# A change to a kernel

A Trainium2 kernel in raw Bass. Each change is traced through the code before it is run; then its result is given, and at the end why.

## The inputs

From the reference program:

~~~python
kernel_name = 'mk_gnn_preln_d2_gnn_r64_a4eb6a'
~~~

The reference program's inputs, by name, type and shape:

~~~text
x: float32 [100000, 64]
src: int32 [25000]
dst: int32 [25000]
edge_attr_32: float32 [25000, 32]
edge_attr_64: float32 [25000, 64]
edge_weight: float32 [25000]
node_vec: float32 [100000]
L0_gnn_mW1: float32 [160, 128]
L0_gnn_mb1: float32 [128]
L0_gnn_mW2: float32 [128, 64]
L0_gnn_mb2: float32 [64]
L0_gnn_uW1: float32 [128, 128]
L0_gnn_ub1: float32 [128]
L0_gnn_uW2: float32 [128, 64]
L0_gnn_ub2: float32 [64]
L1_gnn_W: float32 [192, 128]
L1_gnn_b: float32 [128]
L1_gnn_g1: float32 [128]
L1_gnn_b1: float32 [128]
L1_gnn_g2: float32 [64]
L1_gnn_b2: float32 [64]
~~~

## The kernel

This version passes the check below. Parts that the changes do not touch are left out, as marked.

~~~python
from contextlib import ExitStack
import concourse.bass as bass
from concourse import mybir
F32 = mybir.dt.float32
I32 = mybir.dt.int32
BF16 = mybir.dt.bfloat16
ALU = mybir.AluOpType
ACT = mybir.ActivationFunctionType
X = mybir.AxisListType.X
P = 128
D = 64
H = 128
N = 100000
E = 25000
J = 16
CHUNK = P * J
CHUNKS = -(-N // CHUNK)
NP = CHUNKS * CHUNK
GT = 4
GROUP = GT * P
GROUPS = -(-E // GROUP)
EP = GROUPS * GROUP
TILES = GROUPS * GT
DUMP = NP
ROWS = NP + GROUP + (EP - E)
EPS = 1e-5
assert GROUPS % 2 == 1 and CHUNKS % 2 == 1
def known(n):
    return isinstance(n, int)
def await_(eng, s, n):
    if not known(n) or n > 0:
        eng.wait_ge(s, n)
def build(nc, x, gat, key_cols, key_src, key_dst, ea32_t, ea64_t, edge_w, edge_w_cols, node_w, weights, out):
    agg = nc.dram_tensor("agg_table", [ROWS, D], F32, kind="Internal").ap()
    ctab = nc.dram_tensor("centred_table", [NP, D], F32, kind="Internal").ap()
    nsum = nc.dram_tensor("nsum_table", [ROWS, D], F32, kind="Internal").ap()
    chunk_rows = lambda t, g: t[bass.ds(g * CHUNK, CHUNK), :].rearrange("(p j) d -> p j d", j=J)
    ctx = ExitStack()
    with ctx:
        def sb(name, shape, dt=F32):
            return ctx.enter_context(nc.sbuf_tensor(name, shape, dt))
        def sem(name):
            return ctx.enter_context(nc.semaphore(name))
        bank = [ctx.enter_context(nc.psum_tensor(f"bank{i}", [P, 512], F32)) for i in range(8)]
        ident = sb("ident", [P, P])
        ones = sb("ones", [P, P])
        before = sb("before", [P, GROUP])
        dump_rows = sb("dump_rows", [P, GT], I32)
# ... lines 49 to 67 left out
        ew = sb("ew", [P, TILES])
        nw = sb("nw", [P, CHUNKS * J])
        wsum = sb("wsum", [P, 2])
        wsum_inv = sb("wsum_inv", [P, 2])
        m1 = sb("m1", [P, CHUNKS * J])
        r1 = sb("r1", [P, CHUNKS * J])
# ... lines 74 to 76 left out
        tmp = sb("tmp", [P, 8])
        A1 = sb("A1", [P, 1])
        B1 = sb("B1", [P, 1])
        A2 = sb("A2", [P, 2, D])
        B2 = sb("B2", [P, 2, D])
        coef = sb("coef", [P, 2])
        row_tmp = sb("row_tmp", [P, 4, D])
        kcols = sb("kcols", [P, 2, TILES], I32)
        kcolf = sb("kcolf", [P, 2, TILES])
        gidx = sb("gidx", [P, 2, 2 * GT], I32)
        krow = sb("krow", [P, 2, GROUP], I32)
        eat = sb("eat", [D, 2, GROUP])
        ewr = sb("ewr", [P, 2, GROUP])
        gx = sb("gx", [P, 2, 2 * GT, D])
        gc = sb("gc", [P, 2 * GT, D])
        gsq = sb("gsq", [P, 2 * GT, D])
        gh = sb("gh", [P, 2 * GT, D])
        gst = sb("gst", [P, 4, 2 * GT])
        ght = sb("ght", [P, GROUP])
        ghid = sb("ghid", [P, GROUP])
        gmsg = sb("gmsg", [P, GT, D])
        gtot = sb("gtot", [P, 2, GT, D])
        same = sb("same", [P, 2, GT, GROUP], BF16)
# ... lines 100 to 105 stand in the diff
        sidx = sb("sidx", [P, 2, GT], I32)
        big = sb("big", [P, EP])
        def area(i, shape=(J, D)):
            n = shape[0] * shape[1]
            return big[:, i * J * D:i * J * D + n].rearrange("p (a b) -> p a b", b=shape[1])
        zeros = area(20)
        bcj = lambda ap: ap.rearrange("p (a o) -> p a o", o=1).to_broadcast([P, ap.shape[1], D])
        bcd = lambda ap: ap.rearrange("p (a d) -> p a d", a=1).to_broadcast([P, J, D])
        chain = [sem("dve_chain"), 0]
        s_const = sem("s_const")
        s_cpool = sem("s_cpool")
        s_zero = sem("s_zero")
        s_wdve = sem("s_wdve")
        s_wpe = sem("s_wpe")
        s_cdve = sem("s_cdve")
        NLOADS = 18
        def setup_sync(sp):
            W = weights
            loads = [
                (w_msg1[:, :], W["mW1"][0:P, :]), (w_msg1e[:, :], W["mW1"][P:P + 32, :]),
                (b_msg1[:, :], W["mb1"].rearrange("(p a) -> p a", a=1)), (w_msg2[:, :], W["mW2"]),
                (b_msg2[:, :], W["mb2"].partition_broadcast(P)), (w_upd1[:, :], W["uW1"]),
                (b_upd1[:, :], W["ub1"].rearrange("(p a) -> p a", a=1)), (w_upd2[:, 0:D], W["uW2"]),
# ... lines 129 to 135 left out
            assert len(loads) == NLOADS
# ... lines 137 to 151 left out
        def setup_vector(dve):
# ... lines 153 to 156 left out
            nc.vector.memset(zeros, 0.0).then_inc(s_zero, 1)
# ... lines 158 to 172 left out
            link(nc.vector.tensor_copy(wsum[:, :], bank[0][:, 0:2]))
# ... lines 174 to 177 left out
        def setup_tensor(pe):
# ... lines 179 to 181 left out
            nc.tensor.matmul(bank[0][:, 0:2], ones[:, :], tmp[:, 1:3], start=True, stop=True).then_inc(s_wpe, 1)
        s_step = sem("s_step")
        s_gi = [sem(f"s_gi{b}") for b in range(2)]
        s_ga = [sem(f"s_ga{b}") for b in range(2)]
        s_gx = [sem(f"s_gx{b}") for b in range(2)]
        s_c = sem("s_c")
        s_sq = sem("s_sq")
        s_ss = sem("s_ss")
        s_std = sem("s_std")
        s_h = sem("s_h")
        s_tp = sem("s_tp")
        s_ht = sem("s_ht")
        s_m1 = sem("s_m1")
        s_hid = sem("s_hid")
        s_m2 = sem("s_m2")
        s_msg = sem("s_msg")
        s_hi = sem("s_hi")
        s_rest = sem("s_rest")
        s_mid = sem("s_mid")
        s_low = sem("s_low")
        s_same = sem("s_same")
        s_sidx = sem("s_sidx")
# ... lines 204 to 214 stand in the diff
                sp.dma_start(gidx[:, b, :], gat[bass.ds(g, 1), :, :].rearrange("g p c -> (g p) c")).then_inc(s_gi[b], 16)
            def load(b, g):
                await_(sp, s_same, g - 1)
# ... lines 218 to 228 stand in the diff
                             zeros.rearrange("p j d -> p (j d)")[:, 0:n]).then_inc(s, 16)
            def zero_nsum(g):
                sp.dma_start(chunk_rows(nsum, g), zeros).then_inc(s_znsum, 16)
# ... lines 232 to 252 stand in the diff
                indices(u + 1, 0, u * 2 + 2)
                load(1, u * 2 + 1)
                zero_nsum(u * 2 + 1)
            load(0, GROUPS - 1)
            zero_nsum(CHUNKS - 1)
            zero_tail(nsum, s_znsum)
        def edges0_gpsimd(pool):
            def gather(b, ks):
                for k in ks:
                    pool.indirect_dma_start(gx[:, b, k, :], None, x,
                                            bass.IndirectOffsetOnAxis(gidx[:, b, k:k + 1], 0)).then_inc(s_gx[b], 16)
            def gather_start(u, b, g):
                pool.wait_ge(s_gi[b], 16 * (u + 1))
                await_(pool, s_c, g - 1)
# ... lines 267 to 295 stand in the diff
            ch = sem("p1_chain")
            chm = sem("p1_msg_chain")
            PER = 8
            def msg(b, g):
                dve.wait_ge(s_m2, g + 1)
# ... lines 301 to 308 stand in the diff
            def low(g):
                dve.wait_ge(s_mid, g + 1)
                nc.vector.tensor_tensor(gparts[:, 0, 2, :, :], grest[:, :, :], gparts[:, 0, 1, :, :], ALU.subtract).then_inc(s_low, 1)
            def group(u, b, g):
                k = [0]
                def link(ins):
                    k[0] += 1
                    ins.then_inc(ch, 1)
                    dve.wait_ge(ch, g * PER + k[0])
                rows = gx[:, b, :, :]
                bc = lambda i: gst[:, i, :].rearrange("p (a o) -> p a o", o=1).to_broadcast([P, 2 * GT, D])
                dve.wait_ge(s_gx[b], 128 * (u + 1))
                await_(dve, s_h, g)
                link(nc.vector.reduce_sum(gst[:, 0, :], rows, X))
                link(nc.vector.tensor_scalar(gst[:, 1, :], gst[:, 0, :], 1.0 / D, None, ALU.mult))
                nc.vector.tensor_tensor(gc[:, :, :], rows, bc(1), ALU.subtract).then_inc(s_c, 1)
                dve.wait_ge(s_ga[b], 32 * (u + 1))
                await_(dve, s_m3, g - 1)
                for j in range(GT):
                    half = HALF * (j // 2)
                    ins = nc.vector.tensor_scalar(same[:, b, j, 0:HALF], krow[:, b, half:half + HALF],
                                                  kcolf[:, 0, bass.ds(g * GT + j, 1)], None, ALU.is_equal)
                ins.then_inc(s_same, 1)
# ... lines 332 to 340 left out
                link(nc.vector.reciprocal(gst[:, 0, :], gst[:, 3, :]))
                link(nc.vector.scalar_tensor_tensor(out=dumped[:, b, :], in0=cnt[:, 0, :], scalar=1.0,
                                                    in1=dump_f[:, :], op0=ALU.min, op1=ALU.mult))
                await_(dve, s_tp, g)
                nc.vector.scalar_tensor_tensor(out=gh[:, :, :], in0=gc[:, :, :], scalar=0.0, in1=bc(0),
                                               op0=ALU.max, op1=ALU.mult).then_inc(s_h, 1)
                if not known(g) or g > 0:
                    msg(1 - b, g - 1)
                    low(g - 1)
                assert k[0] == PER
            group(0, 0, 0)
            group(0, 1, 1)
            with dve.Fori(1, GROUPS // 2) as u:
                for b in range(2):
                    group(u, b, u * 2 + b)
            group(GROUPS // 2, 0, GROUPS - 1)
            msg(0, GROUPS - 1)
            low(GROUPS - 1)
        def edges0_scalar(act):
            def late(b, g):
                act.wait_ge(s_msg, g + 1)
                await_(act, s_m3, g)
# ... lines 363 to 373 stand in the diff
                act.wait_ge(s_ss, g + 1)
                nc.scalar.activation(gst[:, 3, :], gst[:, 2, :], ACT.Sqrt, bias=eps_col[:, :],
                                     scale=1.0 / D).then_inc(s_std, 1)
                if not known(g) or g > 0:
                    late(1 - b, g - 1)
# ... lines 379 to 395 stand in the diff
                pe.wait_ge(s_same, g + 1)
                await_(pe, s_tot, g)
                for i in range(GT):
                    pair = i // 2 * 2
                    for j in (pair, pair + 1):
                        for part in range(3):
                            ins = nc.tensor.matmul(bank[3][:, D * i:D * i + D],
                                                   same[:, b, j, P * (i - pair):P * (i - pair) + P],
                                                   gparts[:, 0, part, j, :], start=(j == pair and part == 0),
                                                   stop=(j == pair + 1 and part == 2))
                ins.then_inc(s_m3, 1)
            def group(u, b, g):
                pe.wait_ge(s_h, g + 1)
                for j in range(GT):
                    ins = nc.tensor.transpose(bank[0][:, P * j:P * j + P],
                                              gh[:, 2 * j:2 * j + 2, :].rearrange("p a d -> p (a d)"), ident[:, :])
                ins.then_inc(s_tp, 1)
                if not known(g) or g > 0:
                    sums(1 - b, g - 1)
                pe.wait_ge(s_ht, g + 1)
                pe.wait_ge(s_ga[b], 32 * (u + 1))
                nc.tensor.matmul(bank[1][:, :], w_msg1[:, :], ght[:, :], start=True, stop=False)
                nc.tensor.matmul(bank[1][:, :], w_msg1e[:, :], eat[0:32, b, :], start=False, stop=True).then_inc(s_m1, 1)
                pe.wait_ge(s_hid, g + 1)
                for j in range(GT):
                    ins = nc.tensor.matmul(bank[2][:, D * j:D * j + D], ghid[:, P * j:P * j + P], w_msg2[:, :],
                                           start=True, stop=True)
                ins.then_inc(s_m2, 1)
            group(0, 0, 0)
            group(0, 1, 1)
            with pe.Fori(1, GROUPS // 2) as u:
# ... lines 427 to 429 left out
            sums(0, GROUPS - 1)
# ... lines 431 to 455 left out
        ha = [area(10, (J, 2 * D)), area(12, (J, 2 * D))]
        hts = [area(14, (4, P))[:, :, :], area(15, (4, P))]
        hids = [area(16, (4, P)), area(17, (4, P))]
        nst = big[:, 18 * J * D:18 * J * D + 16 * J].rearrange("p (a j) -> p a j", j=J)
        Q = J // 4
        LAST = CHUNKS - 1
        def periods(eng, period):
            period(0, 0, 0)
            period(0, 1, 1)
            with eng.Fori(1, CHUNKS // 2 - 1) as u:
                for b in range(2):
                    period(u, b, u * 2 + b)
            for g in range(CHUNKS - 3, CHUNKS):
                period(g // 2, g % 2, g)
        def has(g):
            return not known(g) or 0 <= g <= LAST
        def nodes0_sync(sp):
            def load_x(u, b, g):
                await_(sp, s_nc, g - 1)
                sp.dma_start(xin[b], chunk_rows(x, g)).then_inc(s_nx[b], 16)
            def load_a(u, b, g):
                await_(sp, s_ntp, 4 * (g - 1))
                sp.dma_start(ha[b][:, :, D:2 * D], chunk_rows(agg, g)).then_inc(s_na[b], 16)
            def period(u, b, g):
# ... lines 480 to 484 left out
                sp.dma_start(chunk_rows(ctab, g), c1[b]).then_inc(s_nst[b], 16)
            load_x(0, 0, 0)
            load_x(0, 1, 1)
            sp.wait_ge(s_sc, 64 * GROUPS)
# ... lines 489 to 511 left out
        def nodes0_vector(dve):
            cha = sem("p2_chain_sum")
            chb = sem("p2_chain_h")
            def mean(u, b, g):
# ... lines 516 to 520 left out
                nc.vector.tensor_scalar(m1[:, bass.ds(g * J, J)], nst[:, 0, :], 1.0 / D, None, ALU.mult)
# ... lines 522 to 532 left out
            def update(u, b, g, q):
                o = bank[4 + q][:, 0:Q * (D + 1)].rearrange("p (j e) -> p j e", e=D + 1)
# ... lines 535 to 539 left out
                means = m1[:, bass.ds(g * J + Q * q, Q)]
# ... lines 541 to 548 left out
            def scale(g):
                dve.wait_ge(s_nstd1, g + 1)
                nc.vector.reciprocal(r1[:, bass.ds(g * J, J)], nst[:, 8, :])
# ... lines 552 to 575 left out
        def nodes0_scalar(act):
# ... lines 577 to 583 left out
            def turned(g, q):
                act.wait_ge(s_ntp, 4 * g + q + 1)
                nc.scalar.copy(hts[q % 2], bank[q % 2][:, :].rearrange("p (a b) -> p a b", b=P)).then_inc(s_nht, 1)
            def hidden(g, q):
                act.wait_ge(s_nm1, 4 * g + q + 1)
                nc.scalar.activation(hids[q % 2], bank[2 + q % 2][:, :].rearrange("p (a b) -> p a b", b=P), ACT.Relu,
# ... lines 590 to 626 left out
        def nodes0_tensor(pe):
            def turn(b, g, q):
                await_(pe, s_nht, 4 * g + q - 1)
                for j in range(4):
                    ins = nc.tensor.transpose(bank[q % 2][:, P * j:P * j + P], ha[b][:, 4 * q + j, :], ident[:, :])
                ins.then_inc(s_ntp, 1)
            def first(g, q):
                pe.wait_ge(s_nht, 4 * g + q + 1)
                await_(pe, s_nhid, 4 * g + q - 1)
                nc.tensor.matmul(bank[2 + q % 2][:, :], w_upd1[:, :], hts[q % 2].rearrange("p a b -> p (a b)"),
                                 start=True, stop=True).then_inc(s_nm1, 1)
            def second(g, q):
                pe.wait_ge(s_nhid, 4 * g + q + 1)
                await_(pe, s_nc1, 4 * (g - 1) + q + 1)
                for j in range(4):
                    ins = nc.tensor.matmul(bank[4 + q][:, (D + 1) * j:(D + 1) * (j + 1)], hids[q % 2][:, j, :],
# ... lines 643 to 647 left out
            def period(u, b, g):
                turn(b, g, 2)
                first(g, 1)
                second(g, 0)
                turn(b, g, 3)
                first(g, 2)
# ... lines 654 to 657 left out
                first(g, 3)
                second(g, 2)
                if has(g + 1):
                    turn(1 - b, g + 1, 1)
                    first(g + 1, 0)
                second(g, 3)
            pe.wait_ge(s_tot, GROUPS)
# ... lines 665 to 668 left out
            first(0, 0)
# ... lines 670 to 684 left out
        def edges1_sync(sp):
            def indices(u, b, g):
                await_(sp, s_ex[b], 128 * u)
                sp.dma_start(gidx[:, b, :], gat[bass.ds(g, 1), :, :].rearrange("g p c -> (g p) c")).then_inc(s_ei[b], 16)
            def load(b, g):
                await_(sp, s_em, g - 1)
                await_(sp, s_esame, g - 1)
                sp.dma_start(eat[:, b, :], ea64_t[:, bass.ds(g * GROUP, GROUP)]).then_inc(s_ea[b], 16)
                sp.dma_start(krow[:, b, :], key_src[bass.ds(g * GROUP, GROUP)].partition_broadcast(P)).then_inc(s_ea[b], 16)
                await_(sp, s_es, g - 1)
                sp.dma_start(ewr[:, b, :], edge_w[bass.ds(g * GROUP, GROUP)].partition_broadcast(P)).then_inc(s_ew[b], 16)
            indices(0, 0, 0)
            indices(0, 1, 1)
            load(0, 0)
            indices(1, 0, 2)
            load(1, 1)
            with sp.Fori(1, GROUPS // 2) as u:
                indices(u, 1, u * 2 + 1)
                load(0, u * 2)
                indices(u + 1, 0, u * 2 + 2)
                load(1, u * 2 + 1)
            load(0, GROUPS - 1)
        def edges1_gpsimd(pool):
            def gather(u, b, g):
                pool.wait_ge(s_ei[b], 16 * (u + 1))
                await_(pool, s_eh, g - 1)
                pool.sem_inc(s_step, 1)
                for k in range(2 * GT):
                    pool.indirect_dma_start(gx[:, b, k, :], None, ctab,
                                            bass.IndirectOffsetOnAxis(gidx[:, b, k:k + 1], 0)).then_inc(s_ex[b], 16)
            pool.wait_ge(s_nst[0], 16 * (CHUNKS // 2 + 1))
            pool.wait_ge(s_nst[1], 16 * (CHUNKS // 2))
            gather(0, 0, 0)
            gather(0, 1, 1)
            with pool.Fori(1, GROUPS // 2) as u:
                for b in range(2):
                    gather(u, b, u * 2 + b)
            gather(GROUPS // 2, 0, GROUPS - 1)
        def edges1_vector(dve):
# ... lines 724 to 726 left out
            def sums(u, b, g):
                dve.wait_ge(s_et, g + 1)
                dve.wait_ge(s_ew[b], 16 * (u + 1))
                t = tbuf[:, b, :]
                await_(dve, cht, 2 * g)
                nc.vector.tensor_tensor_reduce(out=same_out[:, :], in0=t, in1=ewr[:, b, :], scale=1.0,
                                               scalar=s1[:, 1 - b:2 - b], op0=ALU.mult, op1=ALU.add,
                                               accum_out=s1[:, b:b + 1]).then_inc(cht, 1)
                dve.wait_ge(cht, 2 * g + 1)
                nc.vector.tensor_tensor_reduce(out=ghid[:, :], in0=same_out[:, :], in1=t, scale=1.0,
                                               scalar=s2[:, 1 - b:2 - b], op0=ALU.mult, op1=ALU.add,
                                               accum_out=s2[:, b:b + 1]).then_inc(cht, 1)
                nc.vector.tensor_copy(big[:, bass.ds(g * GROUP, GROUP)], t).then_inc(s_es, 1)
            def group(u, b, g):
# ... lines 741 to 748 left out
                for j in range(GT):
                    ins = nc.vector.tensor_scalar(same[:, 0, j, :], krow[:, b, :], kcolf[:, 1, bass.ds(g * GT + j, 1)],
# ... lines 751 to 755 left out
                nc.vector.scalar_tensor_tensor(
                    out=gh[:, :, :], in0=gx[:, b, :, :], scalar=0.0,
                    in1=gst[:, 0, :].rearrange("p (a o) -> p a o", o=1).to_broadcast([P, 2 * GT, D]),
                    op0=ALU.max, op1=ALU.mult).then_inc(s_eh, 1)
                if not known(g) or g > 0:
                    sums(u - 1 + b, 1 - b, g - 1)
# ... lines 762 to 770 left out
                nc.vector.tensor_tensor(sidx_src[:, bass.ds(g * GT, GT)], cnt[:, 1, :],
                                        kcolf[:, 1, bass.ds(g * GT, GT)], ALU.max)
                assert k[0] == PER
            dve.wait_ge(s_znsum, 16 * (CHUNKS + 1))
            group(0, 0, 0)
            group(0, 1, 1)
            with dve.Fori(1, GROUPS // 2) as u:
# ... lines 778 to 780 left out
            sums(GROUPS // 2, 0, GROUPS - 1)
        def edges1_scalar(act):
            def kept(b, g):
                act.wait_ge(s_em, g + 1)
                await_(act, s_es, g - 1)
                nc.scalar.activation(tbuf[:, b, :], bank[1][:, :], ACT.Identity, bias=b_gate[:, :]).then_inc(s_et, 1)
            def group(u, b, g):
                act.wait_ge(s_ex[b], 128 * (u + 1))
                await_(act, s_ess, g)
                nc.scalar.activation(gsq[:, :, :], gx[:, b, :, :], ACT.Square).then_inc(s_esq, 1)
                act.wait_ge(s_ess, g + 1)
                nc.scalar.activation(gst[:, 3, :], gst[:, 2, :], ACT.Sqrt, bias=eps_col[:, :], scale=1.0 / D).then_inc(s_estd, 1)
                if not known(g) or g > 0:
                    kept(1 - b, g - 1)
                act.wait_ge(s_etp, g + 1)
                nc.scalar.copy(ght[:, :], bank[0][:, :]).then_inc(s_eht, 1)
            group(0, 0, 0)
            group(0, 1, 1)
            with act.Fori(1, GROUPS // 2) as u:
# ... lines 800 to 803 left out
        def edges1_tensor(pe):
            def group(u, b, g):
                pe.wait_ge(s_eh, g + 1)
                for j in range(GT):
                    ins = nc.tensor.transpose(bank[0][:, P * j:P * j + P],
                                              gh[:, 2 * j:2 * j + 2, :].rearrange("p a d -> p (a d)"), ident[:, :])
                ins.then_inc(s_etp, 1)
                pe.wait_ge(s_eht, g + 1)
                pe.wait_ge(s_ea[b], 32 * (u + 1))
                await_(pe, s_et, g)
                nc.tensor.matmul(bank[1][:, :], w_gate[:, :], ght[:, :], start=True, stop=False)
                nc.tensor.matmul(bank[1][:, :], w_gatee[:, :], eat[:, b, :], start=False, stop=True).then_inc(s_em, 1)
            pe.wait_ge(s_nhid, 4 * CHUNKS)
            group(0, 0, 0)
            group(0, 1, 1)
            with pe.Fori(1, GROUPS // 2) as u:
# ... lines 820 to 870 left out
        halves = [bank[b][:, :].rearrange("p (j e) -> p j e", e=P) for b in range(2)]
        def gates_sync(sp):
            def load(u, b, g):
                await_(sp, s_fsame, g - 1)
                sp.dma_start(krow[:, b, :], key_src[bass.ds(g * GROUP, GROUP)].partition_broadcast(P)).then_inc(s_fi[b], 16)
            sp.wait_ge(s_esame, GROUPS)
            load(0, 0, 0)
            load(0, 1, 1)
            with sp.Fori(1, GROUPS // 2) as u:
                for b in range(2):
                    load(u, b, u * 2 + b)
            load(GROUPS // 2, 0, GROUPS - 1)
        def gates_gpsimd(pool):
            def scatter(b, g):
                pool.wait_ge(s_ftot, g + 1)
                pool.wait_ge(s_fsidx, g + 1)
                await_(pool, s_fsc, 64 * g)
                pool.sem_inc(s_step, 1)
                for k in range(GT):
                    pool.indirect_dma_start(nsum, bass.IndirectOffsetOnAxis(sidx[:, b, k:k + 1], 0),
                                            gtot[:, b, k, :], None, compute_op=ALU.add).then_inc(s_fsc, 16)
            pool.wait_ge(s_znsum, 16 * (CHUNKS + 1))
            scatter(0, 0)
            scatter(1, 1)
            with pool.Fori(1, GROUPS // 2) as u:
                for b in range(2):
                    scatter(b, u * 2 + b)
            scatter(0, GROUPS - 1)
        def gates_vector(dve):
            ch = sem("p4_chain")
            PER = 3
            def group(u, b, g):
                k = [0]
                def link(ins):
                    k[0] += 1
                    ins.then_inc(ch, 1)
                    dve.wait_ge(ch, g * PER + k[0])
                dve.wait_ge(s_fe, g + 1)
                link(nc.vector.tensor_scalar(one_f, exp_f, 1.0, None, ALU.add))
                link(nc.vector.reciprocal(sig_f, one_f))
                dve.wait_ge(s_fl, g + 1)
                link(nc.vector.scalar_tensor_tensor(out=soft_c, in0=halves[b][:, :, D:P], scalar=0.0, in1=log_c,
                                                    op0=ALU.max, op1=ALU.add))
                nc.vector.tensor_tensor(gmsg[:, :, :], soft_c, sig_f, ALU.mult).then_inc(s_fmsg, 1)
                dve.wait_ge(s_fi[b], 16 * (u + 1))
                await_(dve, s_fm, g - 1)
                for j in range(GT):
                    ins = nc.vector.tensor_scalar(same[:, b, j, :], krow[:, b, :], kcolf[:, 1, bass.ds(g * GT + j, 1)],
                                                  None, ALU.is_equal)
                ins.then_inc(s_fsame, 1)
                dve.wait_ge(s_fhi, g + 1)
                nc.vector.tensor_tensor(grest[:, :, :], gmsg[:, :, :], gparts[:, b, 0, :, :], ALU.subtract).then_inc(s_frest, 1)
                await_(dve, s_fsc, 64 * (g - 1))
                nc.vector.tensor_copy(sidx[:, b, :], sidx_src[:, bass.ds(g * GT, GT)]).then_inc(s_fsidx, 1)
                dve.wait_ge(s_fmid, g + 1)
                nc.vector.tensor_tensor(gparts[:, b, 2, :, :], grest[:, :, :], gparts[:, b, 1, :, :],
                                        ALU.subtract).then_inc(s_flow, 1)
                assert k[0] == PER
            group(0, 0, 0)
            group(0, 1, 1)
            with dve.Fori(1, GROUPS // 2) as u:
# ... lines 932 to 934 left out
        def gates_scalar(act):
            affs = [ght, ghid]
            def gate(b, g):
                await_(act, s_ftp, g - 1)
                nc.scalar.activation(affs[b][:, :], big[:, bass.ds(g * GROUP, GROUP)], ACT.Identity, bias=B1[:, :],
# ... lines 940 to 950 left out
            def sums(b, g):
                act.wait_ge(s_fm, g + 1)
                await_(act, s_fsc, 64 * (g - 1))
                nc.scalar.copy(gtot[:, b, :, :], bank[3][:, 0:GT * D].rearrange("p (j d) -> p j d", d=D)).then_inc(s_ftot, 1)
            def group(u, b, g):
                if not known(g) or g + 2 < GROUPS:
                    gate(b, g + 2)
                act.wait_ge(s_fmsg, g + 1)
                await_(act, s_fm, g - 1)
                nc.scalar.copy(gparts[:, b, 0, :, :], gmsg[:, :, :]).then_inc(s_fhi, 1)
                if not known(g) or g + 1 < GROUPS:
                    exps(1 - b, g + 1)
                act.wait_ge(s_frest, g + 1)
                nc.scalar.copy(gparts[:, b, 1, :, :], grest[:, :, :]).then_inc(s_fmid, 1)
                if not known(g) or g + 1 < GROUPS:
                    logs(g + 1)
                if not known(g) or g > 0:
                    sums(1 - b, g - 1)
# ... lines 969 to 977 left out
            with act.Fori(1, GROUPS // 2 - 1) as u:
# ... lines 979 to 982 left out
            sums(0, GROUPS - 1)
        def gates_tensor(pe):
            affs = [ght, ghid]
            def turn(b, g):
                pe.wait_ge(s_fg, g + 1)
                await_(pe, s_fmsg, g - 1)
                for j in range(GT):
                    ins = nc.tensor.transpose(bank[b][:, P * j:P * j + P], affs[b][:, P * j:P * j + P], ident[:, :])
                ins.then_inc(s_ftp, 1)
            def group(u, b, g):
                if not known(g) or g + 2 < GROUPS:
                    turn(b, g + 2)
                pe.wait_ge(s_flow, g + 1)
                pe.wait_ge(s_fsame, g + 1)
                await_(pe, s_ftot, g)
                for i in range(GT):
                    for j in range(GT):
                        for part in range(3):
                            ins = nc.tensor.matmul(bank[3][:, D * i:D * i + D], same[:, b, j, P * i:P * i + P],
                                                   gparts[:, b, part, j, :], start=(j == 0 and part == 0),
                                                   stop=(j == GT - 1 and part == 2))
                ins.then_inc(s_fm, 1)
# ... lines 1005 to 1008 left out
            with pe.Fori(1, GROUPS // 2 - 1) as u:
# ... lines 1010 to 1034 left out
        HJ = J // 2
        assert CHUNKS % RING == 1
        def ring_chunks(eng, chunk):
            for g in range(RING):
                chunk(0, g, g)
            with eng.Fori(1, CHUNKS // RING) as u:
                for r in range(RING):
                    chunk(u, r, u * RING + r)
            chunk(CHUNKS // RING, 0, LAST)
        def moments_sync(sp):
            def load(u, r, g):
                await_(sp, s_vsq, g - RING + 1)
                await_(sp, s_vprod, g - RING + 1)
                await_(sp, s_vprod2, g - RING + 1)
                sp.dma_start(vin[r], chunk_rows(nsum, g)).then_inc(s_vx[r], 16)
            sp.wait_ge(s_fg, GROUPS)
            sp.wait_ge(s_fsc, 64 * GROUPS)
            ring_chunks(sp, load)
        def moments_gpsimd(pool):
            def product(u, r, g):
                pool.wait_ge(s_vx[r], 16 * (u + 1))
                await_(pool, s_vacc, g - 1)
                pool.sem_inc(s_step, 1)
                nc.gpsimd.tensor_tensor(vprod[r % 2][:, 0:POOL_J, :], vin[r][:, 0:POOL_J, :],
                                        bcj(nw[:, bass.ds(g * J, POOL_J)]), ALU.mult).then_inc(s_vprod, 1)
            ring_chunks(pool, product)
        def moments_scalar(act):
            def square(u, r, g):
# ... lines 1063 to 1065 left out
                nc.scalar.copy(vw[r % 2], nw[:, bass.ds(g * J, J)]).then_inc(s_vsq, 1)
# ... lines 1067 to 1069 left out
        def moments_vector(dve):
            def product(u, r, g):
                dve.wait_ge(s_vx[r], 16 * (u + 1))
                await_(dve, s_vacc, g - 1)
                nc.vector.tensor_tensor(vprod[r % 2][:, POOL_J:J, :], vin[r][:, POOL_J:J, :],
                                        bcj(nw[:, bass.ds(g * J + POOL_J, J - POOL_J)]), ALU.mult).then_inc(s_vprod2, 1)
# ... lines 1076 to 1080 left out
            def chunk(u, r, g):
                product(u, r, g)
                if not known(g) or g > 0:
# ... lines 1084 to 1093 left out
            dve.wait_ge(s_vm, CHUNKS)
            for h in range(2):
                ins = nc.vector.tensor_tensor(
                    vdiag[0:J, h * HJ:h * HJ + HJ, :], bank[h][0:J, :].rearrange("p (j d) -> p j d", d=D),
                    ident[0:J, h * HJ:h * HJ + HJ].rearrange("p (j o) -> p j o", o=1).to_broadcast([J, HJ, D]), ALU.mult)
            ins.then_inc(s_vdiag, 1)
            dve.wait_ge(s_vrow, 2)
            for i in range(2):
                link(nc.vector.reduce_sum(row_tmp[:, 2 + i, :], bank[2 + i][:, :].rearrange("p (j d) -> p d j", d=D), X))
# ... lines 1103 to 1114 left out
            for i in range(2):
                nc.vector.tensor_copy(coef[:, i:i + 1], bank[4 + i][:, 0:1]).then_inc(s_vcols, 1)
        def moments_tensor(pe):
            def weigh(u, r, g):
                pe.wait_ge(s_vsq, g + 1)
                for h in range(2):
                    ins = nc.tensor.matmul(bank[h][0:J, :], vw[r % 2],
                                           vsq[r % 2][:, h * HJ:h * HJ + HJ, :].rearrange("p j d -> p (j d)"),
                                           start=known(g) and g == 0, stop=known(g) and g == LAST)
# ... lines 1124 to 1126 left out
            pe.wait_ge(s_vacc, CHUNKS)
            for h in range(2):
                ins = nc.tensor.matmul(bank[2][:, :], ones[:, :],
# ... lines 1130 to 1133 left out
            for h in range(2):
                ins = nc.tensor.matmul(bank[3][:, :], ones[0:J, :],
                                       vdiag[0:J, h * HJ:h * HJ + HJ, :].rearrange("p j d -> p (j d)"),
# ... lines 1137 to 1139 left out
            for i, c in enumerate((A2, B2)):
                ins = nc.tensor.transpose(bank[4 + i][:, 0:P], c[:, :, :].rearrange("p a d -> p (a d)"), ident[:, :])
# ... lines 1142 to 1169 left out
        def output_sync(sp):
            def load_c(b, g):
                await_(sp, s_ox1, g - 1)
                await_(sp, s_oh, g - 1)
                sp.dma_start(cin[b], chunk_rows(ctab, g)).then_inc(s_oc[b], 16)
            def load_n(b, g):
                await_(sp, s_oturn, 2 * (g - 1))
                sp.dma_start(sin[b], chunk_rows(nsum, g)).then_inc(s_on[b], 16)
            def store(b, g):
                sp.wait_ge(s_oo, g + 1)
                sp.dma_start(chunk_rows(out, g), oo[b]).then_inc(s_ost[b], 16)
# ... lines 1181 to 1187 left out
            sp.wait_ge(s_vprod, CHUNKS)
            sp.wait_ge(s_vprod2, CHUNKS)
            sp.wait_ge(s_vm, CHUNKS)
# ... lines 1191 to 1197 left out
            sp.wait_ge(s_ost[0], 16 * (CHUNKS // 2 + 1))
            sp.wait_ge(s_ost[1], 16 * (CHUNKS // 2))
        def output_gpsimd(pool):
            def x1(u, b, g):
                pool.wait_ge(s_oc[b], 16 * (u + 1))
                await_(pool, s_oo, g - 1)
                pool.sem_inc(s_step, 1)
                nc.gpsimd.tensor_tensor(ox1[b], cin[b], bcj(m1[:, bass.ds(g * J, J)]), ALU.add).then_inc(s_ox1, 1)
# ... lines 1206 to 1215 left out
            total(CHUNKS // 2, 0, LAST)
        def output_vector(dve):
            def h(u, b, g):
                dve.wait_ge(s_oc[b], 16 * (u + 1))
                await_(dve, s_oz, 2 * (g - 1))
                nc.vector.scalar_tensor_tensor(out=oh[b], in0=cin[b], scalar=0.0, in1=bcj(r1[:, bass.ds(g * J, J)]),
                                               op0=ALU.max, op1=ALU.mult).then_inc(s_oh, 1)
            def argument(b, g):
                for q in range(2):
# ... lines 1225 to 1229 left out
                    nc.vector.tensor_tensor(half(oz[b], q), bank[2 + 2 * b + q][:, :].rearrange("p (j d) -> p j d", d=D),
# ... lines 1231 to 1246 left out
        def output_scalar(act):
            def affine(g, q):
                act.wait_ge(s_oturn, 2 * g + q + 1)
                await_(act, s_oback, 2 * (g - 1) + q + 1)
                nc.scalar.activation(aff[q].rearrange("p j d -> p (j d)"), bank[q][:, :], ACT.Identity,
# ... lines 1252 to 1271 left out
        def output_tensor(pe):
            def turn(u, b, g):
                pe.wait_ge(s_on[b], 16 * (u + 1))
                for q in range(2):
                    await_(pe, s_oaff, 2 * (g - 1) + q + 1)
                    for i in range(pairs):
                        j = q * HJ + 2 * i
                        ins = nc.tensor.transpose(bank[q][:, P * i:P * i + P],
                                                  sin[b][:, j:j + 2, :].rearrange("p a d -> p (a d)"), ident[:, :])
                    ins.then_inc(s_oturn, 1)
            def back(b, g, q):
                pe.wait_ge(s_oaff, 2 * g + q + 1)
                await_(pe, s_oz, 2 * (g - 2) + q + 1)
                for i in range(pairs):
                    ins = nc.tensor.transpose(bank[2 + 2 * b + q][:, P * i:P * i + P],
# ... lines 1287 to 1351 left out
def kernel(**inputs):
# ... lines 1353 to 1356 left out
    def padded(v, rows, fill=None):
        more = np.zeros((rows - v.shape[0],) + v.shape[1:], v.dtype)
# ... lines 1359 to 1364 left out
    cols = lambda v: np.ascontiguousarray(v.reshape(TILES, P).T)
    ends = [padded(a[k], EP).reshape(GROUPS, GT, P) for k in ("src", "dst")]
    arrays = {
# ... lines 1368 to 1376 left out
        "node_w": np.ascontiguousarray(
            padded(a["node_vec"], NP).reshape(CHUNKS, P, J).transpose(1, 0, 2).reshape(P, CHUNKS * J)),
    }
    nc = bacc.Bacc("TRN2", target_bir_lowering=False, num_devices=1)
    def given(name, v):
        return nc.dram_tensor(name, v.shape, mybir.dt.from_np(v.dtype), kind="ExternalInput").ap()
# ... lines 1383 to 1391 left out
~~~

## The check

Each version is built for the chip and then run in the instruction-level simulator with its race detector on. The run must end, and the outputs must be finite and agree with the reference within bounds. A version can fail by a data race, a semaphore race, a deadlock, NaN or inf, wrong values, a read of memory that it has not written, or a refusal by the build. The simulator fills memory that was never written with NaN and refuses most reads of bytes that still belong to an earlier tile.

## Change 1, to the kernel above

~~~diff
--- before.py
+++ after.py
@@ -100,6 +100,7 @@
         same_out = sb("same_out", [P, GROUP])
         gparts = sb("gparts", [P, 2, 3, GT, D], BF16)
         grest = sb("grest", [P, GT, D])
+        sidx_dst = sb("sidx_dst", [P, TILES], I32)
         sidx_src = sb("sidx_src", [P, TILES], I32)
         cnt = sb("cnt", [P, 2, GT])
         dumped = sb("dumped", [P, 2, GT])
@@ -204,11 +205,19 @@
         s_m3 = sem("s_m3")
         s_tot = sem("s_tot")
         s_sc = sem("s_sc")
-        s_zagg = sem("s_zagg")
+        s_zagg = [sem(f"s_zagg{b}") for b in range(2)]
+        s_ztail = sem("s_ztail")
         s_znsum = sem("s_znsum")
         HALF = GT // 2 * P
-        ZCHUNKS = 7
-        assert CHUNKS % ZCHUNKS == 0 and CHUNKS == GROUPS
+        LEAD = 9
+        CATCH = 4
+        LAG = LEAD - CATCH
+        STEADY = LEAD + CATCH
+        ZPART = CHUNKS // (LEAD - 2)
+        assert 3 * CATCH == STEADY - 1 and CHUNKS % (LEAD - 2) == 0 and CHUNKS == GROUPS and LEAD % 2 == 1 and CATCH % 2 == 0
+        s_astep = sem("s_astep")
+        s_stage = sem("s_stage")
+        tots = big[:, 0:GROUPS * GT * D].rearrange("p (j d) -> p j d", d=D)
         def edges0_sync(sp):
             def indices(u, b, g):
                 await_(sp, s_gx[b], 128 * u)
@@ -218,11 +227,18 @@
                 await_(sp, s_m1, g - 1)
                 sp.dma_start(krow[:, b, :], key_dst[bass.ds(g * GROUP, GROUP)].partition_broadcast(P)).then_inc(s_ga[b], 16)
                 sp.dma_start(eat[0:32, b, :], ea32_t[:, bass.ds(g * GROUP, GROUP)]).then_inc(s_ga[b], 16)
-            def zero_agg(k):
-                rows = agg[k * ZCHUNKS * CHUNK:(k + 1) * ZCHUNKS * CHUNK, :]
-                sp.dma_start(rows.rearrange("(k p j) d -> p k (j d)", p=P, j=J),
-                             zeros.rearrange("p j (a d) -> p a (j d)", a=1).to_broadcast([P, ZCHUNKS, J * D])
-                             ).then_inc(s_zagg, 16)
+            def zero_agg(first, end):
+                def zero(b, u):
+                    await_(sp, s_zagg[b], 16 * u)
+                    sp.dma_start(chunk_rows(agg, u * 2 + b), zeros).then_inc(s_zagg[b], 16)
+                if first == 0:
+                    zero(0, 0)
+                    zero(1, 0)
+                with sp.Fori(max(first // 2, 1), end // 2) as u:
+                    for b in range(2):
+                        zero(b, u)
+                if end % 2:
+                    zero(0, end // 2)
             def zero_tail(table, s):
                 n = (ROWS - NP) * D // P
                 sp.dma_start(table[NP:ROWS, :].rearrange("r d -> (r d)").rearrange("(p f) -> p f", f=n),
@@ -232,21 +248,18 @@
             indices(0, 0, 0)
             indices(0, 1, 1)
             load(0, 0)
-            load(1, 1)
             sp.wait_ge(s_zero, 1)
-            zero_tail(agg, s_zagg)
-            zero_agg(0)
-            indices(1, 0, 2)
-            for k in range(1, CHUNKS // ZCHUNKS - 1):
-                zero_agg(k)
-            indices(1, 1, 3)
-            load(0, 2)
-            zero_agg(CHUNKS // ZCHUNKS - 1)
-            indices(2, 0, 4)
-            load(1, 3)
-            for g in range(4):
-                zero_nsum(g)
-            with sp.Fori(2, GROUPS // 2) as u:
+            zero_tail(agg, s_ztail)
+            for g in range(2, STEADY):
+                if g < LEAD:
+                    even = lambda n: n + n % 2
+                    zero_agg(even((g - 2) * ZPART), min(even((g - 1) * ZPART), CHUNKS))
+                indices(g // 2, g % 2, g)
+                load((g - 1) % 2, g - 1)
+                if g >= LEAD:
+                    for c in range(3 * (g - LEAD), 3 * (g - LEAD) + 3):
+                        zero_nsum(c)
+            with sp.Fori(STEADY // 2, GROUPS // 2) as u:
                 indices(u, 1, u * 2 + 1)
                 load(0, u * 2)
                 zero_nsum(u * 2)
@@ -267,29 +280,43 @@
                 pool.sem_inc(s_step, 1)
             def scatter(b, g, pair):
                 if pair == 0:
-                    pool.wait_ge(s_tot, g + 1)
-                    pool.wait_ge(s_sidx, g + 1)
+                    pool.wait_ge(s_stage, g + 1)
                 await_(pool, s_sc, 64 * g + 32 * pair)
                 pool.sem_inc(s_step, 1)
                 for k in (2 * pair, 2 * pair + 1):
                     pool.indirect_dma_start(agg, bass.IndirectOffsetOnAxis(sidx[:, b, k:k + 1], 0),
                                             gtot[:, b, k, :], None, compute_op=ALU.add).then_inc(s_sc, 16)
+            def lead(u, b, g):
+                gather_start(u, b, g)
+                gather(b, range(8))
+            def catch_up(u, b, g):
+                gather_start(u, b, g)
+                for k in range(4):
+                    gather(b, (2 * k, 2 * k + 1))
+                    scatter(k // 2, 2 * (g - LEAD) + k // 2, k % 2)
             def both(u, b, g):
                 gather_start(u, b, g)
                 gather(b, range(4))
-                scatter(1 - b, g - 3, 0)
+                scatter(1 - b, g - LAG, 0)
                 gather(b, range(4, 8))
-                scatter(1 - b, g - 3, 1)
-            for g in range(3):
-                gather_start(g // 2, g % 2, g)
-                gather(g % 2, range(8))
-            pool.wait_ge(s_zagg, 16 * (CHUNKS // ZCHUNKS + 1))
-            both(1, 1, 3)
-            with pool.Fori(2, GROUPS // 2) as u:
+                scatter(1 - b, g - LAG, 1)
+            lead(0, 0, 0)
+            lead(0, 1, 1)
+            with pool.Fori(1, LEAD // 2) as u:
+                for b in range(2):
+                    lead(u, b, u * 2 + b)
+            lead(LEAD // 2, 0, LEAD - 1)
+            pool.wait_ge(s_ztail, 16)
+            pool.wait_ge(s_zagg[0], 16 * (CHUNKS // 2 + 1))
+            pool.wait_ge(s_zagg[1], 16 * (CHUNKS // 2))
+            for g in range(LEAD, STEADY):
+                catch_up(g // 2, g % 2, g)
+            both(STEADY // 2, 1, STEADY)
+            with pool.Fori(STEADY // 2 + 1, GROUPS // 2) as u:
                 for b in range(2):
                     both(u, b, u * 2 + b)
             both(GROUPS // 2, 0, GROUPS - 1)
-            for g in range(GROUPS - 3, GROUPS):
+            for g in range(GROUPS - LAG, GROUPS):
                 scatter(g % 2, g, 0)
                 scatter(g % 2, g, 1)
         def edges0_vector(dve):
@@ -301,8 +328,7 @@
                 nc.vector.tensor_tensor(
                     gmsg[:, :, :], bank[2][:, 0:GT * D].rearrange("p (j d) -> p j d", d=D),
                     b_msg2[:, :].rearrange("p (a d) -> p a d", a=1).to_broadcast([P, GT, D]), ALU.add).then_inc(s_msg, 1)
-                await_(dve, s_sc, 64 * (g - 1))
-                nc.vector.tensor_tensor(sidx[:, b, :], dumped[:, b, :],
+                nc.vector.tensor_tensor(sidx_dst[:, bass.ds(g * GT, GT)], dumped[:, b, :],
                                         kcolf[:, 0, bass.ds(g * GT, GT)], ALU.max).then_inc(s_sidx, 1)
                 dve.wait_ge(s_hi, g + 1)
                 nc.vector.tensor_tensor(grest[:, :, :], gmsg[:, :, :], gparts[:, 0, 0, :, :], ALU.subtract).then_inc(s_rest, 1)
@@ -363,11 +389,23 @@
                 nc.scalar.copy(gparts[:, 0, 0, :, :], gmsg[:, :, :]).then_inc(s_hi, 1)
                 act.wait_ge(s_rest, g + 1)
                 nc.scalar.copy(gparts[:, 0, 1, :, :], grest[:, :, :]).then_inc(s_mid, 1)
-            def sums(b, g):
+            def sums(g):
                 act.wait_ge(s_m3, g + 1)
+                nc.scalar.copy(tots[:, bass.ds(g * GT, GT), :],
+                               bank[3][:, 0:GT * D].rearrange("p (j d) -> p j d", d=D)).then_inc(s_tot, 1)
+            def stage(b, g):
+                act.wait_ge(s_tot, g + 1)
+                act.wait_ge(s_sidx, g + 1)
                 await_(act, s_sc, 64 * (g - 1))
-                nc.scalar.copy(gtot[:, b, :, :], bank[3][:, 0:GT * D].rearrange("p (j d) -> p j d", d=D)).then_inc(s_tot, 1)
+                act.sem_inc(s_astep, 1)
+                nc.scalar.copy(gtot[:, b, :, :], tots[:, bass.ds(g * GT, GT), :])
+                nc.scalar.copy(sidx[:, b, :], sidx_dst[:, bass.ds(g * GT, GT)]).then_inc(s_stage, 1)
             def group(u, b, g):
+                if known(g) and LEAD - 1 <= g < STEADY - 1:
+                    stage(0, 2 * (g - LEAD + 1))
+                    stage(1, 2 * (g - LEAD + 1) + 1)
+                if not known(g) and in_steady or known(g) and g >= STEADY - 1:
+                    stage(b, g - LAG + 1)
                 act.wait_ge(s_c, g + 1)
                 await_(act, s_ss, g)
                 nc.scalar.activation(gsq[:, :, :], gc[:, :, :], ACT.Square).then_inc(s_sq, 1)
@@ -379,17 +417,26 @@
                 act.wait_ge(s_tp, g + 1)
                 nc.scalar.copy(ght[:, :], bank[0][:, :]).then_inc(s_ht, 1)
                 if not known(g) or g > 0:
-                    sums(1 - b, g - 1)
+                    sums(g - 1)
                 act.wait_ge(s_m1, g + 1)
                 nc.scalar.activation(ghid[:, :], bank[1][:, :], ACT.Relu, bias=b_msg1[:, :]).then_inc(s_hid, 1)
+            in_steady = False
             group(0, 0, 0)
             group(0, 1, 1)
-            with act.Fori(1, GROUPS // 2) as u:
+            with act.Fori(1, (LEAD - 1) // 2) as u:
+                for b in range(2):
+                    group(u, b, u * 2 + b)
+            for g in range(LEAD - 1, STEADY - 1):
+                group(g // 2, g % 2, g)
+            in_steady = True
+            with act.Fori((STEADY - 1) // 2, GROUPS // 2) as u:
                 for b in range(2):
                     group(u, b, u * 2 + b)
             group(GROUPS // 2, 0, GROUPS - 1)
             late(0, GROUPS - 1)
-            sums(0, GROUPS - 1)
+            sums(GROUPS - 1)
+            for g in range(GROUPS - LAG + 1, GROUPS):
+                stage(g % 2, g)
         def edges0_tensor(pe):
             def sums(b, g):
                 pe.wait_ge(s_low, g + 1)
~~~

### Trace

1. Hunks in order.
 - Adds `sidx_dst` [P, 196] I32, 784 bytes per partition.
 - `s_zagg` becomes two semaphores. `s_ztail`, `s_astep` and `s_stage` are new, with LEAD=9, CATCH=4, LAG=5, STEADY=13, ZPART=7. `tots` is a view of `big`.
 - SP: `zero_agg` goes chunk by chunk in two chained streams, and the prologue runs to g=12.
 - Pool: lead, catch_up and both phases; scatters wait on `s_stage`.
 - DVE: `msg` writes `sidx_dst` and loses its `s_sc` wait.
 - ACT: `sums` writes `tots`; `stage` copies into `gtot` and `sidx`; the loops are split.

2. Constants. CHUNKS = GROUPS = 49, TILES = 196. The assert needs 3*4 == 12, 49 % 7 == 0, 9 odd and 4 even; all hold. The visible SBUF tensors come to about 165 KiB against roughly 208 KiB, so 784 bytes is small. Semaphores grow by four; the total cannot be formed from the printed lines.

3. Does `tots` overlap `zeros`? `big` has 25088 columns. `tots` is columns 0..12543, and `zeros` = `area(20)` is 20480..21503. They are disjoint, so the zeroing DMAs read only zeros.

4. Zero coverage. The ranges for g=2..8 are (0,8), (8,14), (14,22), (22,28), (28,36), (36,42), (42,49). The first issues chunks 0 and 1, then `Fori(1, 4)` gives 2..7. The last gives `Fori(21, 24)` for 42..47, and `end % 2` gives `zero(0, 24)` for chunk 48. Even stream: 25 DMAs, odd: 24. Pool waits for 16*25 and 16*24, which match. Each DMA first waits for 16*u, so only one is in flight per semaphore and no partial count can mislead. The tail is 600*64/128 = 300 columns on its own semaphore, waited at 16.

5. SP prologue. g=2: `indices(1,0,2)`, `load(1,1)`. g=12: `indices(6,0,12)`, `load(1,11)`. The Fori from u=6 gives `indices(6,1,13)`, `load(0,12)`, `indices(7,0,14)`, `load(1,13)`; u=23 ends with indices 48 and load 47, and load 48 follows. `zero_nsum`: g=9..12 gives chunks 0..11, the loop 12..47, then 48. That is 49 chunks plus the tail, matching `16 * (CHUNKS + 1)`.

6. Pool counts. Leads: 0, 1, 2..7, 8. catch_up 9..12 scatters (0,1), (2,3), (4,5), (6,7); k=0,1 take slot 0 and k=2,3 slot 1, matching group parity. `both(6,1,13)` scatters 8 from slot 0. The loop 14..47 scatters 9..42, `both(24,0,48)` scatters 43 from slot 1, and the tail 44..48. Every group is scattered once, in order. The chain 64*g + 32*pair is intact.

7. ACT counts. Fori(1,4) covers 2..7 with `in_steady` False, evaluated as the loop is traced. Groups 8..11 stage (0,1), (2,3), (4,5), (6,7). Fori(6,24) covers 12..47 and stages 8..43. Group 48 stages 44, and the tail stages 45..48. The parity of g-4 equals b. All 49 are staged in order, so `s_stage` >= g+1 identifies group g.

8. Can the new waits close a cycle?
 - ACT group 9 at `stage(1,3)` waits for `s_sc` >= 128. That is Pool catch_up(9), which needs `s_stage` >= 2 (ACT group 8), `s_gi[1]` >= 80, all zeros, and `s_c` >= 8. SP at g=9 needs gathers of group 7 for its indices, so none of it needs ACT group 9.
 - ACT group 11 at `stage(1,7)` waits for 384, from catch_up(11). That needs `s_c` >= 10, so DVE group 9, whose rows come from catch_up(9), and stages 4 and 5 from ACT group 10. Its indices follow `load(1,9)` and need `s_m1` >= 8.
 - Middle, g=20: `stage(0,16)` needs `s_sc` >= 960, scatters 0..14. Scatter 14 is in both(19), needing `s_stage` >= 15 from ACT group 18 and `s_c` >= 18 from DVE group 17. `s_sidx` >= 17 comes in DVE group 17 and `s_tot` >= 17 in ACT group 17.
 - End: `stage` 45 needs 64*44, ending with scatter 43 in both(48); `stage` 48 needs 64*47, supplied by the Pool tail from stages 44..46. No cycle.

9. Slot reuse. `stage(b, g)` overwrites group g-2's `gtot` and `sidx`, behind `await_(act, s_sc, 64 * (g - 1))`. Group g-1's first pair is issued only at that same count, so its increments cannot stand in. Only the second copy increments `s_stage`; is the first finished? The PSUM page of the Trainium skill states ScalarE's queue is strict FIFO and engine-attached updates fire on completion. FIFO alone does not spell out the first copy's write visibility, but the printed DVE `same` loops publish several writes by one last increment too, the form the detector accepts on an in-order engine. `stage` reads `tots` behind a wait on `s_tot`, so its read-after-write on ACT is guarded.

10. DVE without the `s_sc` wait: `sidx_dst` has private columns per group, so there is nothing to overwrite. ACT reads them after `s_sidx`. `dumped` keeps its slot scheme. PE's reuse of bank 3 still waits `s_tot`, which fires on evacuation.

11. Do the node phase's writes into `big` hit live `tots`? SP issues `load_x(0,0,0)` before its `s_sc` wait. The area of `xin` is left out. `ha`, `hts`, `hids` and `nst` take areas 10..18, so `xin` and `c1` would be in 0..9 or above 18. Areas 0..9 hold groups 0..39. SP has passed `load(0, 48)`, which waits `s_m1` >= 47, hence `s_ht` from ACT group 46, after stage 42. Covered. DVE enters after `low(48)` needs `s_mid` 49, after stage 44.

12. `ha[0]` covers columns 10240..12287 and `ha[1]` starts at 12288: groups 40..48, of which 45..48 are staged last. The agg half is loaded after `sp.wait_ge(s_sc, 64 * GROUPS)`. The h half is written in unprinted DVE lines. It is a normalised value that plausibly needs a standard deviation from ACT (`s_nstd1` is the printed analogue), whose queue puts those after the tail stages. No printed line shows a conflict; this stays the riskiest access.

13. Operand legality. `scalar.copy` of I32 is exact here even if it passes through fp32: indices stay near 100952, below 2^24. ACT reads bank 3 at fp32 and writes SBUF. `tots[:, bass.ds(g * GT, GT), :]` is a dynamic slice of a free dimension, partitions fixed. `s_astep` has no waiter, so its increment cannot satisfy anything.

14. Weighing: counts, parity and progress all close, and agg is fully zeroed before the first accumulate. The riskiest access is `tots` in areas reused by the node phase, closed for the x loads by `load(0, 48)`'s `s_m1` wait and for the agg half by the full `s_sc` wait; the h half rests on unseen lines. The forecast is a pass, with some residue for a race there or a builder objection to the int32 ACT copy.

Verdict before the run: it passes the check (chance of passing: 82 in 100).

### Result

The version passed the check.

## Why change 1 passed

A near version failed with a semaphore race:

~~~text
SemaphoreRace: SP (I-5811) waits for semaphore $134 s_zagg >= 16, which can be met by SP (I-76) (incremented it to 16) and also by SP (I-77) (incremented it to 32): on hardware the wait may pass after either.
~~~

From that version to this one:

~~~diff
--- before.py
+++ after.py
@@ -206,5 +206,6 @@
         s_tot = sem("s_tot")
         s_sc = sem("s_sc")
-        s_zagg = sem("s_zagg")
+        s_zagg = [sem(f"s_zagg{b}") for b in range(2)]
+        s_ztail = sem("s_ztail")
         s_znsum = sem("s_znsum")
         HALF = GT // 2 * P
@@ -228,9 +229,15 @@
                 sp.dma_start(eat[0:32, b, :], ea32_t[:, bass.ds(g * GROUP, GROUP)]).then_inc(s_ga[b], 16)
             def zero_agg(first, end):
+                def zero(b, u):
+                    await_(sp, s_zagg[b], 16 * u)
+                    sp.dma_start(chunk_rows(agg, u * 2 + b), zeros).then_inc(s_zagg[b], 16)
                 if first == 0:
-                    sp.dma_start(chunk_rows(agg, 0), zeros).then_inc(s_zagg, 16)
-                with sp.Fori(max(first, 1), end) as c:
-                    sp.wait_ge(s_zagg, 16 * c)
-                    sp.dma_start(chunk_rows(agg, c), zeros).then_inc(s_zagg, 16)
+                    zero(0, 0)
+                    zero(1, 0)
+                with sp.Fori(max(first // 2, 1), end // 2) as u:
+                    for b in range(2):
+                        zero(b, u)
+                if end % 2:
+                    zero(0, end // 2)
             def zero_tail(table, s):
                 n = (ROWS - NP) * D // P
@@ -243,8 +250,9 @@
             load(0, 0)
             sp.wait_ge(s_zero, 1)
-            zero_tail(agg, s_zagg)
+            zero_tail(agg, s_ztail)
             for g in range(2, STEADY):
                 if g < LEAD:
-                    zero_agg((g - 2) * ZPART, (g - 1) * ZPART)
+                    even = lambda n: n + n % 2
+                    zero_agg(even((g - 2) * ZPART), min(even((g - 1) * ZPART), CHUNKS))
                 indices(g // 2, g % 2, g)
                 load((g - 1) % 2, g - 1)
@@ -299,5 +307,7 @@
                     lead(u, b, u * 2 + b)
             lead(LEAD // 2, 0, LEAD - 1)
-            pool.wait_ge(s_zagg, 16 * (CHUNKS + 1))
+            pool.wait_ge(s_ztail, 16)
+            pool.wait_ge(s_zagg[0], 16 * (CHUNKS // 2 + 1))
+            pool.wait_ge(s_zagg[1], 16 * (CHUNKS // 2))
             for g in range(LEAD, STEADY):
                 catch_up(g // 2, g % 2, g)
~~~

The easiest place to break was the counting of the agg-zeroing DMAs. In the near version the tail and chunk 0 both incremented `s_zagg` with no wait between them, and the first loop trip waited `sp.wait_ge(s_zagg, 16 * c)` with c = 1. The message says that count "can be met by SP (I-76) (incremented it to 16) and also by SP (I-77) (incremented it to 32)". These are likely the tail DMA and the chunk 0 DMA.

Here the tail has `s_ztail`, and each parity has its own semaphore. `await_(sp, s_zagg[b], 16 * u)` stands before every later DMA of that parity, so one DMA per semaphore is in flight and each count names one. Pool then waits for `s_ztail` 16, `s_zagg[0]` 16 * 25 = 400 and `s_zagg[1]` 16 * 24 = 384, which are the full totals, before the first accumulate into agg.

The rule comes from the message. The DMA page agrees: engine completions of two DMAs sharing one semaphore can fill an earlier one's count.

The new staging holds through `await_(act, s_sc, 64 * (g - 1))`, which frees the `gtot` and `sidx` slots, and `pool.wait_ge(s_stage, g + 1)`. Behaviour on a chip: not run.

The trace in hindsight. The forecast was right. Step 4 decided it: one DMA in flight per `s_zagg[b]`, the tail on its own semaphore, totals 25 and 24. Steps 6 to 9 recount correctly.

Step 2 has a false number: "The visible SBUF tensors come to about 165 KiB". The printed declarations add to about 164,800 bytes, near 161 KiB.

Step 11 guessed the areas of `xin` and `c1`, and step 12 rested on left-out DVE lines for the h half. The pass settles, for the simulator, the race doubt in the reused `big` areas and the builder's view of the int32 ACT copy. It settles neither on a chip.

To carry over. When zeroing DMAs are split into a chained series, check that every other DMA on that semaphore, such as a tail, whose increment a link's wait does not count has its increment ordered after that wait or after the increments that the wait counts.
